# A change to a kernel

A Trainium2 kernel in raw Bass. Each change is traced through the code before it is run; then its result is given, and at the end why.

## The inputs

The reference program's inputs, by name, type and shape:

~~~text
x: float32 [32, 128, 128]
ctx_1024: float32 [32, 128, 128]
mask_Bx1xSxS2_ff0: float32 [32, 1, 128, 128]
mask_Bx1xSxS2_ik1: int32 [32, 1, 128, 128]
L0_xattn_wo_w: float32 [128, 128]
L0_xattn_wo_b: float32 [128]
L0_ffn_Wr: float32 [128, 8]
L0_ffn_br: float32 [8]
L0_ffn_W1: float32 [8, 128, 512]
L0_ffn_b1: float32 [8, 512]
L0_ffn_W2: float32 [8, 512, 128]
L0_ffn_b2: float32 [8, 128]
L1_xattn_wq: float32 [128, 128]
L1_xattn_wk: float32 [128, 128]
L1_xattn_wv: float32 [128, 128]
L1_xattn_wo: float32 [128, 128]
L1_xattn_bq: float32 [128]
L1_xattn_bk: float32 [128]
L1_xattn_bv: float32 [128]
L1_xattn_bo: float32 [128]
L1_ffn_clip_x: float32 [1]
L1_ffn_clip_down: float32 [1]
L1_ffn_w_gate: float32 [352, 128]
L1_ffn_w_up: float32 [352, 128]
L1_ffn_w_down: float32 [128, 352]
L2_xattn_Wq: float32 [128, 128]
L2_xattn_bq: float32 [128]
L2_xattn_Wk: float32 [128, 128]
L2_xattn_bk: float32 [128]
L2_xattn_Wv: float32 [128, 128]
L2_xattn_bv: float32 [128]
L2_xattn_Wo: float32 [128, 128]
L2_xattn_bo: float32 [128]
L2_ffn_slot_init: float32 [64, 128]
L2_ffn_slot_scale: float32 [64, 1]
L2_ffn_w1: float32 [64, 256]
L2_ffn_b1: float32 [64]
L2_ffn_w2: float32 [64, 64]
L2_ffn_b2: float32 [64]
L2_ffn_gru_wih: float32 [384, 128]
L2_ffn_gru_whh: float32 [384, 128]
L2_ffn_gru_bih: float32 [384]
L2_ffn_gru_bhh: float32 [384]
L2_ffn_wv: float32 [128, 128]
L2_ffn_bv: float32 [128]
L2_ffn_wo: float32 [128, 128]
L2_ffn_bo: float32 [128]
L2_ffn_tau: float32 [1]
L3_xattn_Wq: float32 [128, 1024]
L3_xattn_Wkv: float32 [128, 2048]
L3_xattn_Wout: float32 [1024, 128]
L3_xattn_bout: float32 [128]
L3_ffn_sw1: float32 [128, 256]
L3_ffn_sw2: float32 [128, 256]
L3_ffn_sw3: float32 [256, 128]
L3_ffn_ew1: float32 [8, 128, 256]
L3_ffn_ew2: float32 [8, 128, 256]
L3_ffn_ew3: float32 [8, 256, 128]
L3_ffn_rw: float32 [128, 8]
L3_ffn_rb: float32 [8]
~~~

## The kernel

This version passes the check below. Parts that the changes do not touch are left out, as marked.

~~~python
from contextlib import ExitStack
import concourse.bass as bass
import numpy as np
from concourse import mybir
F32 = mybir.dt.float32
BF16 = mybir.dt.bfloat16
F16 = mybir.dt.float16
I32 = mybir.dt.int32
ALU = mybir.AluOpType
ACT = mybir.ActivationFunctionType
AX = mybir.AxisListType.X
RMAX = bass.bass_isa.ReduceOp.max
P = 128
B, S, D = 32, 128, 128
G = 4
NG = B // G
T = G * S
H = 16
# ... lines 19 to 21 left out
BLK = 8
NU = G * H // BLK
E0, HID0 = 8, 512
C0 = HID0 // P
# ... lines 26 to 32 left out
EPS = 1e-5
MAGIC = 1.5 * 2.0 ** 23
# ... lines 35 to 41 stand in the diff
          ("wvs", 128), ("wos", 128), ("slot", 128), ("slot_scale", 1), ("rw3", E3),
          ("hm", 4), ("hms", 4), ("below", E0 * E0)]
# ... lines 44 to 54 stand in the diff
    for name, n in cols:
        out[name] = (at, n)
        at += n
# ... lines 58 to 67 stand in the diff
        def sem(name):
            return stack.enter_context(nc.semaphore(name))
        x_all = sb("x_all", [P, B, D])
        h_all = sb("h_all", [P, NG * NC1, T])
        big = sb("big", [P, max(BIG0, BIG3)])
# ... lines 73 to 81 left out
        ones = sb("ones", [P, P])
# ... lines 83 to 93 left out
        xm = sb("xm", [P, G, D])
        yTm = sb("yTm", [P, T])
# ... lines 96 to 99 left out
        yT = sb("yT", [P, T])
        qT = sb("qT", [P, T])
# ... lines 102 to 117 left out
        ctxTl = oT
        hT = sb("hT", [P, 8, T])
# ... lines 120 to 126 stand in the diff
        def W(name, p=P):
            a, n = W_AT[name]
            return w[0:p, a:a + n]
# ... lines 130 to 132 left out
        def row_bcast(name, n):
            return R(name).unsqueeze(1).to_broadcast([P, n, R_AT[name][1]])
# ... lines 135 to 142 stand in the diff
        small_loaded = sem("small_loaded")
        large_loaded = sem("large_loaded")
        out_stored = sem("out_stored")
        setup_v = sem("setup_v")
        w_rounded = sem("w_rounded")
        w_turned = sem("w_turned")
        diag_ready = sem("diag_ready")
        scales_psum = sem("scales_psum")
# ... lines 151 to 156 stand in the diff
            counted.append(s)
            return s
        group_loaded = isem("group_loaded")
        group_loaded2 = isem("group_loaded2")
        mask_loaded = isem("mask_loaded")
        class Stream:
            def __init__(self, name, x, y, yT):
                self.x, self.y, self.yT = x, y, yT
                self.x_ready = isem(f"x_ready_{name}")
                self.ln_stats = isem(f"ln_stats_{name}")
                self.ln_mean = isem(f"ln_mean_{name}")
                self.ln_var = isem(f"ln_var_{name}")
                self.ln_rstd = isem(f"ln_rstd_{name}")
                self.y_ready = isem(f"y_ready_{name}")
                self.yT_psum = isem(f"yT_psum_{name}")
                self.yT_ready = isem(f"yT_ready_{name}")
                self.st = sb(f"st_{name}", [P, G, 6])
                self.mv = sb(f"mv_{name}", [P, G, 2])
# ... lines 175 to 181 stand in the diff
        x_kept = isem("x_kept")
        x_copied = isem("x_copied")
        down_psum = isem("down_psum")
        steps = isem("steps")
        router_steps = isem("router_steps")
        def attention_sems(n):
            names = ["q_psum", "k_psum", "v_psum", "q_col", "k_col", "v_row", "v_hi", "v_rest", "v_mid", "v_ready",
                     "q_ready", "scores", "masked", "maxed", "exps", "transposed", "p_hi", "p_lo", "pv",
                     "o_read", "o_recip", "normed", "oT_psum", "oT_ready", "out_psum", "bias_added",
                     "chunk_added"]
# ... lines 192 to 199 stand in the diff
                 "aT", "gates_psum", "rz_in", "rz", "n_in", "n", "new", "newT_psum", "newT", "val_psum", "val",
                 "oT_psum", "oT", "out_psum", "bias_added"]}
        def linker(v, semaphore):
            count = [0]
            def link(m):
                count[0] += 1
                m.then_inc(semaphore, 1)
                v.wait_ge(semaphore, count[0])
            return link
        def layernorm_stats_dve(v, f, n, x_number):
            if x_number:
                v.wait_ge(f.x_ready, x_number)
            for b in range(G):
                m = v.bn_stats(f.st[:, b, :], f.x[:, b, :])
            m.then_inc(f.ln_stats, 1)
            v.wait_ge(f.ln_stats, n)
            for b in range(G):
                m = v.bn_aggr(f.mv[:, b, :], f.st[:, b, :])
            m.then_inc(f.ln_mean, 1)
            v.wait_ge(f.ln_mean, n)
            v.tensor_scalar(f.ve[:, :], f.mv[:, :, 1], EPS, None, ALU.add).then_inc(f.ln_var, 1)
# ... lines 221 to 237 left out
        def copy_yT_act(a, f, n, bank, out):
            a.wait_ge(f.yT_psum, n)
            a.activation(out, ps[:, bank, :], ACT.Copy).then_inc(f.yT_ready, 1)
        def project_k_pe(pe, s, wk, of):
            pe.matmul(ps[:, 1, :], wk, of[:, :], start=True, stop=True).then_inc(s["k_psum"], 1)
        def project_q_pe(pe, s, f, n, wq):
            pe.wait_ge(f.yT_ready, n)
            pe.matmul(ps[:, 0, :], wq, f.yT[:, :], start=True, stop=True).then_inc(s["q_psum"], 1)
# ... lines 246 to 249 left out
        def attention_pe(pe, s, k_in, before_pv, between):
# ... lines 251 to 254 left out
            for t in range(NU + 2):
                if t < NU:
# ... lines 257 to 259 left out
                    for k in range(BLK):
                        j, a = divmod(k, 2)
                        at = 32 * (2 * c + a)
# ... lines 263 to 307 left out
        def keys_act(a, s, bk):
            a.wait_ge(s["k_psum"], 1)
            a.activation(kT[:, :], ps[:, 1, :], ACT.Identity, bias=bk).then_inc(s["k_col"], 1)
# ... lines 311 to 321 left out
        def queries_act(a, s, bq):
            a.wait_ge(s["q_psum"], 1)
            a.activation(qT[:, :], ps[:, 0, :], ACT.Identity, bias=bq).then_inc(s["q_col"], 1)
        def attention_act(a, s, v_src, between):
            for t in range(NU + 2):
# ... lines 327 to 335 left out
                if t < NU:
# ... lines 337 to 339 left out
                    for k in range(BLK):
                        m = a.activation(pb[:, u % 2, k * S:(k + 1) * S], src[:, k * S:(k + 1) * S], ACT.Exp,
                                         bias=nm[:, u % 2, k:k + 1])
# ... lines 343 to 349 left out
        def values_pool(g, s, v_src):
            heads = v_src[:, :, :].rearrange("p b (h d) -> p (b h) d", h=H)
            rest = r0[:, :, :].rearrange("p b (h d) -> p (b h) d", h=H)
# ... lines 353 to 414 left out
        def router_dve(v, link, bias):
            v.wait_ge(moe["logits"], 1)
# ... lines 417 to 424 left out
            link(v.tensor_tensor(cmp_b[:, :, :], cmp_b[:, :, :],
                                 W("below").unsqueeze(1).to_broadcast([P, G, E0 * E0]), ALU.mult))
            v.tensor_tensor(lg[:, :, :], lg[:, :, :], gs[:, 0:G].unsqueeze(2).to_broadcast([P, G, E0]),
# ... lines 428 to 434 stand in the diff
            link(v.tensor_reduce(gs[:, G:2 * G], gate[:, :, :], AX, ALU.add))
            link(v.reciprocal(gs[:, 2 * G:3 * G], gs[:, G:2 * G]))
            v.tensor_tensor(gate[:, :, :], gate[:, :, :], gs[:, 2 * G:3 * G].unsqueeze(2).to_broadcast([P, G, E0]),
                            ALU.mult).then_inc(moe["gates"], 1)
            v.wait_ge(moe["gates"], 1)
        def router_act(a):
            a.wait_ge(moe["shifted"], 1)
            a.activation(gate[:, :, :], lg[:, :, :], ACT.Exp).then_inc(moe["gate_exp"], 1)
        def expert_pe(pe, e, chunks, w_out):
            if e == 0:
                pe.wait_ge(moe["shifted"], 1)
            else:
                pe.wait_ge(moe["combined"], e)
            for b in range(G):
                for c in range(chunks):
                    m = pe.matmul(ps[:, 7, b * D:(b + 1) * D], hT[:, (e * chunks + c) % 8, b * S:(b + 1) * S],
                                  w_out[:, e, c, :], start=(c == 0), stop=(c == chunks - 1))
            m.then_inc(moe["expert"], 1)
        def combine_dve(v, e, gated):
            v.wait_ge(moe["expert"], e + 1)
            if e:
                v.wait_ge(moe["combined"], e)
            for b in range(G):
                m = v.scalar_tensor_tensor(xm[:, b, :], ps[:, 7, b * D:(b + 1) * D],
                                           gate[:, b, e:e + 1] if gated else 1.0, xm[:, b, :], ALU.mult, ALU.add)
            m.then_inc(moe["combined"], 1)
        HALF0, HALF1, OUTPUT = range(3)
        def item_order(n_experts):
            order = [HALF0, HALF1]
# ... lines 464 to 476 stand in the diff
                for n in table.get((place, t), ()):
                    work(n)
            return between
        def extended(between, extra):
            def both(place, t):
# ... lines 482 to 536 stand in the diff
                sp.dma_start(w[:, :], w_d).then_inc(small_loaded, 16)
                sp.dma_start(rows[:, :], r_d.partition_broadcast(P)).then_inc(small_loaded, 16)
                for k, src in enumerate((wg_d, wu_d)):
                    for c, (at, m) in enumerate(CH1):
# ... lines 541 to 547 stand in the diff
                g.memset(ones[:, :], 1.0)
# ... lines 549 to 552 left out
                g.memset(va[:, :, :, 0, DH:DH + 1], 1.0).then_inc(setup_g, 1)
# ... lines 554 to 559 stand in the diff
                v.tensor_copy(identb[:, :], ident).then_inc(w_rounded, 1)
# ... lines 561 to 597 left out
            def _(pe):
# ... lines 599 to 618 left out
                pe.matmul(ps[:, 4, 0:3 * D], hsT[:, :], W("whh"), start=True, stop=True).then_inc(slots_psum, 1)
            @block.scalar
            def _(a):
                a.wait_ge(small_loaded, 16 * n_small)
                a.activation(sc[:, 6:7], R("clip_x"), ACT.Sigmoid)
                a.activation(sc[:, 7:8], R("clip_down"), ACT.Sigmoid)
        first, last = counted[0].num, counted[-1].num
        assert [s.num for s in counted] == list(range(first, last + 1))
        def next_iteration():
            nc.gpsimd.sem_clear(range(first, last + 1))
            nc.all_engine_barrier()
        def mask0_add(v, out, scores, b):
            return v.tensor_tensor(out, scores, mask0[:, b, :].unsqueeze(1).to_broadcast([P, BLK, S]), ALU.add)
# ... lines 632 to 635 left out
        s1 = dict(att_b, has_mask=True, has_projections=True, k_there=(att_b["k_col"], 1))
# ... lines 637 to 639 left out
        def x_group(g):
            return x_all[:, bass.ds(g * G, G), :]
        A_START, A_STEPS0, A_MID, A_STEPS1, A_END = PLAN_A
        first0 = A_START
# ... lines 644 to 650 stand in the diff
                front.x = x_group(g0)
                experts.x = x_group(g0)
            if has_1:
# ... lines 654 to 666 stand in the diff
                    if has_0:
# ... lines 668 to 677 stand in the diff
                def _(pe):
                    def items(*numbers):
                        if has_m:
                            for n in numbers:
                                experts0_pe(pe, order0[n])
                    def late_yT():
                        if has_0:
                            pe.wait_ge(s0["masked"], NU)
                        transpose_y_pe(pe, late, 1, 0)
# ... lines 687 to 706 stand in the diff
                    if has_0:
                        attention_oT_pe(pe, s0)
                    def out_0(place, t):
                        if has_0 and (place, t) == (0, 0):
                            attention_out_pe(pe, s0, W("wo0"))
                    if has_1:
                        attention_pe(pe, s1, kT, (front.x_ready, 1) if has_0 else None,
                                     extended(beside(items, order0, first1, A_STEPS1, PE_PLACES), out_0))
# ... lines 715 to 732 stand in the diff
                    def items(*numbers):
# ... lines 734 to 758 stand in the diff
                    if has_1:
# ... lines 760 to 766 stand in the diff
                        copy_yT_act(a, experts, 1, 7, yTm[:, :])
                @block.gpsimd
# ... lines 769 to 776 stand in the diff
                        g.tensor_tensor(x_group(g1), x_group(g1), row_bcast("bo1", G), ALU.add)\
                            .then_inc(s1["bias_added"], 1)
                        if has_0:
                            g.wait_ge(front.x_ready, 1)
                        values_pool(g, s1, o)
                    if has_0:
                        layernorm_pool(g, experts, 1)
                    if has_1:
                        layernorm_pool(g, late, 2)
                @block.vector
                def _(v):
                    router_link = linker(v, router_steps)
                    link = linker(v, steps)
                    def items(*numbers):
                        if has_m:
                            for n in numbers:
                                experts0_dve(v, order0[n])
                    def late_mask():
                        v.wait_ge(mask_loaded, 16)
                        link(v.tensor_scalar(mask1[:, :, :], mask1i[:, :, :], 0.0, NEG, ALU.is_equal, ALU.mult))
                        v.tensor_scalar(mask1[:, :, :], mask1[:, :, :], 100.0, None, ALU.add)
                    def late_apply():
# ... lines 799 to 826 stand in the diff
                    if has_1:
# ... lines 828 to 830 left out
                    def out_0(place, t):
                        if has_0 and (place, t) == (3, 0):
# ... lines 833 to 836 left out
                            v.scalar_tensor_tensor(x_group(g0), r0[:, :, :], 0.0, x_group(g0), ALU.max, ALU.add)\
# ... lines 838 to 859 stand in the diff
                        v.tensor_tensor(x_group(g1), tiles(4), x_group(g1), ALU.add).then_inc(late.x_ready, 1)
                        layernorm_stats_dve(v, late, 2, 1)
                        layernorm_apply_dve(v, late, 2)
                        v.wait_ge(late.y_ready, 2)
# ... lines 864 to 894 left out
        with nc.Fori(0, NG // UNROLL_B) as i:
            with nc.Block() as block:
# ... lines 897 to 930 left out
                def _(v):
                    link = linker(v, steps)
# ... lines 933 to 1066 left out
        front.x, experts.x = xg, xm
# ... lines 1068 to 1085 left out
                    def items(*numbers):
                        if experts_too:
                            for n in numbers:
                                experts3_pe(pe, order3[n], alone)
# ... lines 1090 to 1262 left out
                    def items(*numbers):
                        if experts_too:
                            for n in numbers:
                                experts3_act(a, order3[n], alone)
# ... lines 1267 to 1371 left out
                    def items(*numbers):
                        if experts_too:
                            for n in numbers:
                                experts3_dve(v, order3[n], alone)
# ... lines 1376 to 1526 left out
def kernel(**inputs):
# ... lines 1528 to 1532 left out
    def pad(v):
        return np.concatenate([v, np.zeros((P - v.shape[0], v.shape[1]), v.dtype)], axis=0)
    h_of = np.arange(P) // DH % 4
    head = (h_of[:, None] == np.arange(4)[None, :]).astype(np.float32)
# ... lines 1537 to 1543 stand in the diff
        "bq2": col(a["L2_xattn_bq"]), "bk2": col(a["L2_xattn_bk"]),
# ... lines 1545 to 1547 left out
        "slot": np.tile(a["L2_ffn_slot_init"], (2, 1)), "slot_scale": np.tile(a["L2_ffn_slot_scale"], (2, 1)),
# ... lines 1549 to 1558 left out
    def down(v, chunks):
        return v.reshape(v.shape[0], chunks, P, v.shape[2]).transpose(2, 0, 1, 3).reshape(P, -1)
# ... lines 1561 to 1566 stand in the diff
    arrays = {
# ... lines 1568 to 1574 stand in the diff
        "wg": a["L1_ffn_w_gate"], "wu": a["L1_ffn_w_up"], "wd": a["L1_ffn_w_down"],
# ... lines 1576 to 1584 left out
~~~

## The check

Each version is built for the chip and then run in the instruction-level simulator with its race detector on. The run must end, and the outputs must be finite and agree with the reference within bounds. A version can fail by a data race, a semaphore race, a deadlock, NaN or inf, wrong values, a read of memory that it has not written, or a refusal by the build. The simulator fills memory that was never written with NaN and refuses most reads of bytes that still belong to an earlier tile.

## Change 1, to the kernel above

~~~diff
--- before.py
+++ after.py
@@ -35,7 +35,7 @@
 QMAX = 127.0
 NEG = -1.0e30
 PSCALE = 2.0 ** 14
-W_COLS = [("ident", 128), ("wo0", 128), ("wr0", E0), ("b1_0", E0 * C0), ("b2_0", 128),
+W_COLS = [("ident", 128), ("wo0", 128), ("wr0", E0), ("b2_0", 128),
           ("wq1", 128), ("wk1", 128), ("wv1", 128), ("wo1", 128), ("bq1", 1), ("bk1", 1),
           ("wq2", 128), ("wk2", 128), ("wv2", 128), ("wo2", 128), ("bq2", 1), ("bk2", 1),
           ("w1x", HR), ("w1m", HR), ("w2s", SLOTS), ("b1s", 1), ("wih", 3 * D), ("whh", 3 * D),
@@ -44,11 +44,11 @@
 R_COLS = [("br0", E0), ("wo_b0", D), ("bv1", D), ("bo1", D), ("bv2", D), ("bo2", D), ("b2s", SLOTS),
           ("bih", 3 * D), ("bhh", 3 * D), ("bvs", D), ("bos", D), ("bout3", D), ("rb3", E3),
           ("clip_x", 1), ("clip_down", 1), ("tau", 1)]
-PE_PLACES = (1, 2)
-ACT_PLACES = (1, 2)
-DVE_PLACES = (1, 2)
+PE_PLACES = (1, 2, 2)
+ACT_PLACES = (1, 2, 2)
+DVE_PLACES = (1, 2, 2)
 DVE_OUTPUT_PLACE = 3
-PLAN_A = (2, (2, 1, 2, 1, 1, 2, 1, 1), 1, (1, 2, 1, 1, 2, 1, 1, 1), 0)
+PLAN_A = (0, (0, 0, 0, 2, 3, 3, 3, 3), 2, (3, 3, 3, 3, 2, 3, 3, 2), 0)
 PLAN_C = (0, (2, 2, 2, 2, 2, 1, 2, 0, 1, 1))
 def places(cols):
     at, out = 0, {}
@@ -58,10 +58,21 @@
     return out, at
 W_AT, W_N = places(W_COLS)
 R_AT, R_N = places(R_COLS)
-BIG0 = 2 * E0 * HID0
+NT = 2 * T // P + E0 - 1
+NQ = (NT + 3) // 4
+NWS = 4
+WT0 = 2 * HID0 + C0
+TURN = NWS * WT0
+TURN_T = TURN + NT * D
+BACK = TURN_T + NT * D
+CONST = BACK + 2 * G * D
+RANK_CONST = P + 16 + 4
+GATE_T = CONST + RANK_CONST
+INDEX = GATE_T + T
+BIG0 = INDEX + 48
 BIG3 = 4 * IC3 * D + 3 * (E3 + 1) * HID3
 NE3 = E3 + 1
-def build(nc, x_d, ctx_d, ctxT_d, mask0_d, mask1_d, w_d, r_d, big0_d, big3_d, wg_d, wu_d, wd_d, out_d):
+def build(nc, x_d, ctx_d, ctxT_d, mask0_d, mask1_d, w_d, r_d, rank_d, we0_d, big3_d, wg_d, wu_d, wd_d, out_d):
     with ExitStack() as stack:
         def sb(name, shape, dt=F32):
             return stack.enter_context(nc.sbuf_tensor(name, shape, dt))
@@ -120,7 +131,8 @@
         lg = sb("lg", [P, G, E0])
         cmp_a = sb("cmp_a", [P, G, E0 * E0])
         cmp_b = sb("cmp_b", [P, G, E0 * E0])
-        sel = sb("sel", [P, G, E0])
+        sel_z = sb("sel_z", [P, G + 1, E0])
+        sel = sel_z[:, 0:G, :]
         gate = sb("gate", [P, G, E0])
         gs = sb("gs", [P, 4 * G])
         ps = stack.enter_context(nc.psum_tensor("ps", [P, 8, 512], F32))
@@ -135,8 +147,24 @@
         def tiles(k, n=D):
             return ps[:, k, 0:G * n].rearrange("p (b n) -> p b n", b=G)
         ident = W("ident")
-        w1_0 = big[:, 0:E0 * HID0].rearrange("p (e c m) -> p e c m", e=E0, c=C0)
-        w2_0 = big[:, E0 * HID0:BIG0].rearrange("p (e c m) -> p e c m", e=E0, c=C0)
+        ws0 = big[:, 0:NWS * WT0].rearrange("p (s n) -> p s n", s=NWS)
+        w1_0 = ws0[:, :, 0:HID0].rearrange("p s (c m) -> p s c m", c=C0)
+        w2_0 = ws0[:, :, HID0:2 * HID0].rearrange("p s (c m) -> p s c m", c=C0)
+        b1_0 = ws0[:, :, 2 * HID0:WT0]
+        xs = big[:, TURN:TURN_T].rearrange("p (t d) -> p t d", t=NT)
+        xsT = big[:, TURN_T:BACK]
+        yg = big[:, BACK:CONST].rearrange("p (k d) -> p k d", k=2 * G)
+        tri = big[:, CONST:CONST + P]
+        iota = big[0:1, CONST + P:CONST + P + NT]
+        fills = big[:, CONST + P + 16:CONST + P + 20]
+        gateT = big[0:E0, GATE_T:GATE_T + T]
+        idx = big[:, INDEX:INDEX + 8].bitcast(I32)
+        idx_late = big[:, INDEX + 8:INDEX + 16].bitcast(I32)
+        gab = big[:, INDEX + 16:INDEX + 24]
+        gab_late = big[:, INDEX + 24:INDEX + 32]
+        tile_e = big[0:1, INDEX + 32:INDEX + 32 + NT].bitcast(I32)
+        xs_d = nc.dram_tensor("sorted_in", (NT * P, D), F32).ap()
+        ys_d = nc.dram_tensor("sorted_out", (NT * P, D), F32).ap()
         q3_w, k3_w, v3_w, o3_w = (big[:, i * IC3 * D:(i + 1) * IC3 * D].rearrange("p (c m) -> p c m", c=IC3)
                                   for i in range(4))
         f3 = big[:, 4 * IC3 * D:BIG3].rearrange("p (w e c m) -> p w e c m", w=3, e=NE3, c=C3)
@@ -151,6 +179,7 @@
         slots_ready = sem("slots_ready")
         slots_psum = sem("slots_psum")
         setup_g = sem("setup_g")
+        sorted_zero = sem("sorted_zero")
         counted = []
         def isem(name):
             s = sem(name)
@@ -175,7 +204,6 @@
                 self.ve = sb(f"ve_{name}", [P, G])
                 self.rs = sb(f"rs_{name}", [P, G])
         front = Stream("front", xg, y, yT)
-        gateT = qT[0:E0, :]
         expert_y = hT[:, 7, :].rearrange("p (b d) -> p b d", b=G)
         experts = Stream("experts", xm, expert_y, yTm)
         late = Stream("late", None, y, yT)
@@ -192,8 +220,10 @@
             return {name: isem(f"{name}_{n}") for name in names}
         att_a = attention_sems("a")
         att_b = attention_sems("b")
+        weights_loaded = [isem(f"weights_loaded_{n}") for n in range(NWS)]
         moe = {name: isem(f"moe_{name}") for name in
-               ["logits", "logit_row", "shifted", "gate_exp", "gates", "gateT_psum", "gateT", "hid_psum",
+               ["sel", "rank", "index", "tiles", "scattered", "sorted_loaded", "xT_psum", "xT", "turned_back",
+                "stored", "gathered", "first_added", "b2_added", "logits", "logit_row", "shifted", "gate_exp", "gates", "gateT_psum", "gateT", "hid_psum",
                 "hid_act", "hid_dve", "expert", "combined", "b2_psum", "silu", "gated", "gate_psum"]}
         slot = {name: isem(f"slot_{name}") for name in
                 ["hid_psum", "hid", "logits", "shifted", "exps", "alpha", "in_psum", "in_ready", "wsum", "aT_psum",
@@ -428,7 +458,8 @@
                             ALU.subtract).then_inc(moe["shifted"], 1)
             link(v.tensor_tensor(cmp_a[:, :, :], cmp_a[:, :, :], cmp_b[:, :, :], ALU.add))
             link(v.tensor_reduce(sel[:, :, :], ca, AX, ALU.add))
-            link(v.tensor_scalar(sel[:, :, :], sel[:, :, :], 2.0, None, ALU.is_lt))
+            v.tensor_scalar(sel[:, :, :], sel[:, :, :], 2.0, None, ALU.is_lt).then_inc(moe["sel"], 1)
+            v.wait_ge(moe["sel"], 1)
         def router_gates_dve(v, link):
             v.wait_ge(moe["gate_exp"], 1)
             link(v.tensor_tensor(gate[:, :, :], gate[:, :, :], sel[:, :, :], ALU.mult))
@@ -464,13 +495,34 @@
             for e in range(n_experts - 1):
                 order += [3 * (e + 1) + HALF0, 3 * e + OUTPUT, 3 * (e + 1) + HALF1]
             return order + [3 * (n_experts - 1) + OUTPUT]
-        order0, order3 = item_order(E0), item_order(NE3)
+        order3 = item_order(NE3)
+        def sorted_order():
+            order = []
+            for t in range(NT + 2):
+                if t < NT and t % 4 == 0:
+                    order.insert(max(0, len(order) - 2), ("turn", t // 4))
+                if t < NT:
+                    order.append(("hidden", t))
+                if t >= 2:
+                    order.append(("output", t - 2))
+                    if (t - 2) % 4 == 3 or t - 2 == NT - 1:
+                        order.append(("back", (t - 2) // 4))
+            return order
+        order0 = sorted_order()
+        bank0, bank0_before, last_in_bank = {}, {}, {}
+        for item in order0:
+            if item[0] in ("turn", "hidden"):
+                bank0[item] = 5 + len(bank0) % 2
+                bank0_before[item] = last_in_bank.get(bank0[item])
+                last_in_bank[bank0[item]] = item
+        def quad(q):
+            return 4 * q, min(4 * q + 4, NT)
         def beside(work, order, first, counts, places, output_place=None):
             table, n = {}, first
             for t, count in enumerate(counts):
                 at = 0
                 for i in range(count):
-                    at = max(at, output_place if order[n] % 3 == OUTPUT and output_place is not None else places[i])
+                    at = max(at, output_place if output_place is not None and order[n] % 3 == OUTPUT else places[i])
                     table.setdefault((at, t), []).append(n)
                     n += 1
             def between(place, t):
@@ -482,55 +534,163 @@
                 extra(place, t)
                 between(place, t)
             return both
-        def experts0_pe(pe, n):
-            e, kind = divmod(n, 3)
-            if kind == OUTPUT:
-                pe.wait_ge(moe["hid_act"], 2 * (e + 1))
-                pe.wait_ge(moe["hid_dve"], 2 * (e + 1))
-                expert_pe(pe, e, C0, w2_0)
-                return
-            for c in (2 * kind, 2 * kind + 1):
-                k = e * C0 + c
-                if k >= 2:
-                    pe.wait_ge(moe["hid_act" if k % 2 == 0 else "hid_dve"], k // 2)
-                pe.matmul(ps[:, 5 + k % 2, :], w1_0[:, e, c, :], yTm[:, :], start=True, stop=True)\
-                    .then_inc(moe["hid_psum"], 1)
-        def experts0_act(a, n):
-            e, kind = divmod(n, 3)
-            if kind != OUTPUT:
-                k = e * C0 + 2 * kind
-                a.wait_ge(moe["hid_psum"], k + 1)
-                if k >= 8:
-                    a.wait_ge(moe["expert"], (k - 8) // C0 + 1)
-                a.activation(hT[:, k % 8, :], ps[:, 5, :], ACT.Relu, bias=W("b1_0")[:, k:k + 1])\
-                    .then_inc(moe["hid_act"], 1)
-        def experts0_dve(v, n):
-            e, kind = divmod(n, 3)
-            if kind == OUTPUT:
-                combine_dve(v, e, True)
-                return
-            k = e * C0 + 2 * kind + 1
-            v.wait_ge(moe["hid_psum"], k + 1)
-            if k >= 8:
-                v.wait_ge(moe["expert"], (k - 8) // C0 + 1)
-            v.tensor_scalar(hT[:, k % 8, :], ps[:, 6, :], W("b1_0")[:, k:k + 1], 0.0, ALU.add, ALU.max)\
-                .then_inc(moe["hid_dve"], 1)
+        def experts0_pe(pe, item):
+            kind, n = item
+            if kind in ("turn", "hidden"):
+                before = bank0_before[item]
+                if before is None:
+                    pe.wait_ge(*((moe["gateT"], 1) if bank0[item] == 5 else (moe["b2_added"], 1)))
+                elif before[0] == "turn":
+                    pe.wait_ge(moe["xT"], before[1] + 1)
+                else:
+                    pe.wait_ge(moe["hid_act"], before[1] + 1)
+                    pe.wait_ge(moe["hid_dve"], before[1] + 1)
+            if kind == "turn":
+                first, end = quad(n)
+                if n == 0:
+                    pe.wait_ge(moe["sorted_loaded"], 16)
+                for t in range(first, end):
+                    m = pe.transpose(ps[:, bank0[item], (t - first) * P:(t - first + 1) * P], xs[:, t, :], ident)
+                m.then_inc(moe["xT_psum"], 1)
+            elif kind == "hidden":
+                pe.wait_ge(moe["xT"], n // 4 + 1)
+                pe.wait_ge(weights_loaded[n % NWS], 16 * (n // NWS + 1))
+                for c in range(C0):
+                    m = pe.matmul(ps[:, bank0[item], c * P:(c + 1) * P], w1_0[:, n % NWS, c, :],
+                                  xsT[:, n * P:(n + 1) * P], start=True, stop=True)
+                m.then_inc(moe["hid_psum"], 1)
+            elif kind == "output":
+                pe.wait_ge(moe["hid_act"], n + 1)
+                pe.wait_ge(moe["hid_dve"], n + 1)
+                if n % 4 == 0 and n:
+                    pe.wait_ge(moe["turned_back"], n // 4)
+                for c in range(C0):
+                    m = pe.matmul(ps[:, 7, (n % 4) * D:(n % 4 + 1) * D], hT[:, n % 4, c * P:(c + 1) * P],
+                                  w2_0[:, n % NWS, c, :], start=(c == 0), stop=(c == C0 - 1))
+                m.then_inc(moe["expert"], 1)
+        def experts0_act(a, item):
+            kind, n = item
+            if kind == "turn":
+                first, end = quad(n)
+                a.wait_ge(moe["xT_psum"], n + 1)
+                a.activation(xsT[:, first * P:end * P], ps[:, bank0[item], 0:(end - first) * P], ACT.Copy)\
+                    .then_inc(moe["xT"], 1)
+            elif kind == "hidden":
+                a.wait_ge(moe["hid_psum"], n + 1)
+                if n >= 4:
+                    a.wait_ge(moe["expert"], n - 3)
+                for c in range(2):
+                    m = a.activation(hT[:, n % 4, c * P:(c + 1) * P], ps[:, bank0[item], c * P:(c + 1) * P], ACT.Relu,
+                                     bias=b1_0[:, n % NWS, c:c + 1])
+                m.then_inc(moe["hid_act"], 1)
+            elif kind == "back":
+                first, end = quad(n)
+                a.wait_ge(moe["expert"], end)
+                a.activation(xs[:, first:end, :].rearrange("p t d -> p (t d)"), ps[:, 7, 0:(end - first) * D], ACT.Copy)\
+                    .then_inc(moe["turned_back"], 1)
+        def experts0_dve(v, item):
+            kind, n = item
+            if kind == "hidden":
+                v.wait_ge(moe["hid_psum"], n + 1)
+                if n >= 4:
+                    v.wait_ge(moe["expert"], n - 3)
+                for c in range(2, C0):
+                    m = v.tensor_scalar(hT[:, n % 4, c * P:(c + 1) * P], ps[:, bank0[item], c * P:(c + 1) * P],
+                                        b1_0[:, n % NWS, c:c + 1], 0.0, ALU.add, ALU.max)
+                m.then_inc(moe["hid_dve"], 1)
+        def rank_pe(pe):
+            pe.wait_ge(moe["sel"], 1)
+            pe.matmul(ps[:, 7, 0:(G + 1) * E0], tri, sel_z[:, :, :].rearrange("p b e -> p (b e)"), start=True, stop=False)
+            for b in range(G):
+                m = pe.matmul(ps[:, 7, (b + 1) * E0:(G + 1) * E0].rearrange("p (b e) -> p b e", e=E0), ones[:, :],
+                              sel_z[:, b:b + 1, :].to_broadcast([P, G - b, E0]), start=False, stop=(b == G - 1))
+            m.then_inc(moe["rank"], 1)
+        def rank_dve(v, link):
+            filled = cmp_a[:, 0, 0:4 * E0].rearrange("p (e j) -> p e j", e=E0)
+            n_tiles = cmp_a[:, 0, 32:40]
+            before = cmp_a[:, 0, 40:48]
+            after = cmp_a[:, 0, 48:56]
+            product = cmp_a[:, 1, :].rearrange("p (e f) -> p e f", e=E0)
+            pos = cmp_a[:, 2, 0:G * E0].rearrange("p (b e) -> p b e", b=G)
+            part = cmp_a[:, 2, 32:64].rearrange("p (b e) -> p b e", b=G)
+            later = cmp_a[:, 3, 0:G]
+            both = cmp_a[:, 3, G:2 * G]
+            n_before = cmp_a[0:1, 3, 16:16 + NT]
+            compared = cmp_b[0:1, 0:2, :].rearrange("p a n -> p (a n)")[:, 0:NT * E0].rearrange("p (t e) -> p t e", t=NT)
+            is_later = cmp_b[:, 2, 0:G * E0].rearrange("p (b e) -> p b e", b=G)
+            rest = cmp_b[:, 3, 0:G * E0].rearrange("p (b e) -> p b e", b=G)
+            total = ps[:, 7, G * E0:(G + 1) * E0]
+            v.wait_ge(moe["rank"], 1)
+            link(v.tensor_tensor(filled, total.unsqueeze(2).to_broadcast([P, E0, 4]),
+                                 fills.unsqueeze(1).to_broadcast([P, E0, 4]), ALU.is_gt))
+            link(v.tensor_reduce(n_tiles, filled, AX, ALU.add))
+            link(v.tensor_tensor(product, n_tiles.unsqueeze(1).to_broadcast([P, E0, E0]),
+                                 W("below").rearrange("p (e f) -> p e f", e=E0), ALU.mult))
+            link(v.tensor_reduce(before, product, AX, ALU.add))
+            link(v.scalar_tensor_tensor(pos, before.unsqueeze(1).to_broadcast([P, G, E0]), float(P),
+                                        ps[:, 7, 0:G * E0].rearrange("p (b e) -> p b e", b=G), ALU.mult, ALU.add))
+            link(v.tensor_tensor(pos, pos, sel, ALU.mult))
+            v.tensor_reduce(both, pos, AX, ALU.add)
+            link(v.tensor_reduce(later, pos, AX, ALU.max))
+            v.tensor_tensor(idx[:, 0:G], both, later, ALU.subtract)
+            v.tensor_copy(idx[:, G:2 * G], later).then_inc(moe["index"], 1)
+            link(v.tensor_tensor(after, before, n_tiles, ALU.add))
+            link(v.tensor_tensor(compared, iota.unsqueeze(2).to_broadcast([1, NT, E0]),
+                                 after[0:1, :].unsqueeze(1).to_broadcast([1, NT, E0]), ALU.is_ge))
+            link(v.tensor_reduce(n_before, compared, AX, ALU.add))
+            v.tensor_scalar(tile_e, n_before, float(E0 - 1), None, ALU.min).then_inc(moe["tiles"], 1)
+            link(v.tensor_tensor(is_later, pos, later.unsqueeze(2).to_broadcast([P, G, E0]), ALU.is_equal))
+            link(v.tensor_tensor(part, gate[:, :, :], is_later, ALU.mult))
+            v.tensor_reduce(gab[:, G:2 * G], part, AX, ALU.add)
+            link(v.tensor_tensor(rest, gate[:, :, :], part, ALU.subtract))
+            link(v.tensor_reduce(gab[:, 0:G], rest, AX, ALU.add))
         def gates_pe(pe):
-            pe.wait_ge(moe["hid_act"], 2 * E0)
+            pe.wait_ge(moe["gates"], 1)
             for b in range(G):
                 m = pe.transpose(ps[0:E0, 5, b * S:(b + 1) * S], gate[:, b, :], ident)
             m.then_inc(moe["gateT_psum"], 1)
         def gates_dve(v):
             v.wait_ge(moe["gateT_psum"], 1)
-            v.tensor_copy(gateT[:, :], ps[0:E0, 5, :]).then_inc(moe["gateT"], 1)
+            v.tensor_copy(gateT, ps[0:E0, 5, :]).then_inc(moe["gateT"], 1)
         def biases_pe(pe):
             pe.wait_ge(moe["gateT"], 1)
-            pe.wait_ge(moe["hid_dve"], 2 * E0)
             for b in range(G):
                 m = pe.matmul(ps[:, 6, b * D:(b + 1) * D], gateT[:, b * S:(b + 1) * S], W("b2_0", E0),
                               start=True, stop=True)
             m.then_inc(moe["b2_psum"], 1)
-        n_small, n_large = 9, 2
+        def scatter_pool(g):
+            g.wait_ge(moe["index"], 1)
+            for k in range(2 * G):
+                g.indirect_dma_start(xs_d, bass.IndirectOffsetOnAxis(ap=idx[:, k:k + 1], axis=0),
+                                     expert_y[:, k % G, :], None).then_inc(moe["scattered"], 16)
+        def gather_pool(g):
+            for k in range(2 * G):
+                g.indirect_dma_start(yg[:, k, :], None, ys_d,
+                                     bass.IndirectOffsetOnAxis(ap=idx_late[:, k:k + 1], axis=0))\
+                    .then_inc(moe["gathered"], 16)
+        def sorted_sp(sp, gathers):
+            def load(t):
+                e = sp.value_load(tile_e[:, t:t + 1], min_val=0, max_val=E0 - 1)
+                sp.dma_start(ws0[:, t % NWS, :], we0_d[bass.ds(e, 1), :, :].rearrange("e p n -> p (e n)"))\
+                    .then_inc(weights_loaded[t % NWS], 16)
+            sp.wait_ge(moe["tiles"], 1)
+            for t in range(NWS):
+                load(t)
+            sp.wait_ge(moe["scattered"], 16 * 2 * G)
+            sp.dma_start(xs[:, :, :], xs_d.rearrange("(t p) d -> p t d", p=P)).then_inc(moe["sorted_loaded"], 16)
+            if gathers:
+                sp.wait_ge(moe["gathered"], 16 * 2 * G)
+            for t in range(NT):
+                if t + NWS < NT:
+                    sp.wait_ge(moe["expert"], t + 1)
+                    load(t + NWS)
+                if t % 4 == 3 or t == NT - 1:
+                    first, end = quad(t // 4)
+                    sp.wait_ge(moe["turned_back"], t // 4 + 1)
+                    sp.dma_start(ys_d.rearrange("(t p) d -> p t d", p=P)[:, first:end, :], xs[:, first:end, :])\
+                        .then_inc(moe["stored"], 16)
+            sp.wait_ge(moe["stored"], 16 * NQ)
+        n_small, n_large = 9, 3
         with nc.Block() as block:
             @block.sync
             def _(sp):
@@ -541,7 +701,9 @@
                         sp.dma_start(hT[0:m, 3 * k + c, 0:D], src[at:at + m, :]).then_inc(small_loaded, 16)
                 sp.dma_start(hT[:, 6, 0:FF1], wd_d).then_inc(small_loaded, 16)
                 sp.dma_start(x_all[:, :, :], x_d.rearrange("b s d -> s b d")).then_inc(large_loaded, 16)
-                sp.dma_start(big[:, 0:BIG0], big0_d).then_inc(large_loaded, 16)
+                sp.dma_start(big[:, CONST:CONST + RANK_CONST], rank_d).then_inc(large_loaded, 16)
+                sp.wait_ge(sorted_zero, 1)
+                sp.dma_start(xs_d.rearrange("(t p) d -> p t d", p=P), xs[:, :, :]).then_inc(large_loaded, 16)
                 sp.wait_ge(large_loaded, 16 * n_large)
             @block.gpsimd
             def _(g):
@@ -554,6 +716,8 @@
             @block.vector
             def _(v):
                 link = linker(v, setup_v)
+                v.memset(sel_z[:, :, :], 0.0)
+                v.memset(xs[:, :, :], 0.0).then_inc(sorted_zero, 1)
                 v.memset(gsc[:, :], 0.0)
                 v.memset(usc[:, :], 0.0)
                 v.wait_ge(small_loaded, 16 * n_small)
@@ -644,7 +808,7 @@
         first_mid = first0 + sum(A_STEPS0)
         first1 = first_mid + A_MID
         first_end = first1 + sum(A_STEPS1)
-        assert first_end + A_END == 3 * E0 and A_START >= 2
+        assert first_end + A_END == len(order0)
         def iteration_a(g0, gm, g1):
             has_0, has_m, has_1 = g0 is not None, gm is not None, g1 is not None
             if has_0:
@@ -654,13 +818,12 @@
                 late.x = x_group(g1)
             def in_attention(table):
                 def extra(place, t):
-                    if has_1 and (place, t) in table:
+                    if (place, t) in table:
                         table[(place, t)]()
                 return extra
             def without_attention(table):
-                if has_1:
-                    for key in table:
-                        table[key]()
+                for key in table:
+                    table[key]()
             with nc.Block() as block:
                 @block.sync
                 def _(sp):
@@ -668,10 +831,14 @@
                         sp.dma_start(ctxT[:, :], ctxT_d[:, bass.ds(g0 * T, T)]).then_inc(group_loaded, 16)
                         sp.dma_start(ctx[:, :, :], ctx_rows[:, bass.ds(g0 * G, G), :]).then_inc(group_loaded, 16)
                         sp.dma_start(mask0[:, :, :], mask0_rows[:, bass.ds(g0 * G, G), :]).then_inc(group_loaded, 16)
-                        sp.wait_ge(group_loaded, 48)
                     if has_1:
                         sp.dma_start(mask1i[:, :, :], mask1_rows[:, bass.ds(g1 * G, G), :]).then_inc(mask_loaded, 16)
                         sp.dma_start(ctxTl[:, :], ctxT_d[:, bass.ds(g1 * T, T)]).then_inc(group_loaded2, 16)
+                    if has_m:
+                        sorted_sp(sp, has_1)
+                    if has_0:
+                        sp.wait_ge(group_loaded, 48)
+                    if has_1:
                         sp.wait_ge(group_loaded2, 16)
                         sp.wait_ge(mask_loaded, 16)
                 @block.tensor
@@ -687,20 +854,25 @@
                     def late_k():
                         pe.wait_ge(group_loaded2, 16)
                         project_k_pe(pe, s1, W("wk1"), ctxTl)
-                    late_work = {(1, NU): late_yT, (2, NU): late_k,
-                                 (1, NU + 1): lambda: project_q_pe(pe, s1, late, 1, W("wq1"))}
+                    late_work = {}
+                    if has_m:
+                        late_work.update({(0, 0): lambda: gates_pe(pe), (0, 1): lambda: biases_pe(pe)})
+                    if has_1:
+                        late_work.update({(1, NU): late_yT, (2, NU): late_k,
+                                          (1, NU + 1): lambda: project_q_pe(pe, s1, late, 1, W("wq1"))})
                     if has_m:
                         router_pe(pe, W("wr0"))
-                    items(0)
                     if has_0:
                         transpose_y_pe(pe, front, 1, 4)
-                    items(*range(1, first0))
+                    if has_m:
+                        rank_pe(pe)
+                    items(*range(first0))
                     if has_0:
                         attention_pe(pe, s0, ctxT, (front.yT_ready, 1),
                                      extended(beside(items, order0, first0, A_STEPS0, PE_PLACES), in_attention(late_work)))
                     else:
+                        without_attention(late_work)
                         items(*range(first0, first_mid))
-                        without_attention(late_work)
                     if has_1:
                         project_v_pe(pe, s1, W("wv1"), ctxTl)
                     items(*range(first_mid, first1))
@@ -715,18 +887,13 @@
                     else:
                         out_0(0, 0)
                         items(*range(first1, first_end))
-                    items(*range(first_end, 3 * E0))
-                    if has_m:
-                        gates_pe(pe)
+                    items(*range(first_end, len(order0)))
                     if has_1:
                         attention_oT_pe(pe, s1)
-                    if has_m:
-                        biases_pe(pe)
-                    if has_1:
                         attention_out_pe(pe, s1, W("wo1"))
                     if has_0:
                         if has_m:
-                            pe.wait_ge(moe["combined"], E0)
+                            pe.wait_ge(moe["turned_back"], NQ)
                         transpose_y_pe(pe, experts, 1, 7)
                 @block.scalar
                 def _(a):
@@ -734,25 +901,23 @@
                         if has_m:
                             for n in numbers:
                                 experts0_act(a, order0[n])
-                    late_work = {(2, NU): lambda: copy_yT_act(a, late, 1, 0, yT[:, :]),
-                                 (0, NU + 1): lambda: keys_act(a, s1, W("bk1")),
-                                 (2, NU + 1): lambda: queries_act(a, s1, W("bq1"))}
-                    if has_m:
-                        a.activation(xm[:, :, :], x_group(gm), ACT.Copy).then_inc(experts.x_ready, 1)
-                    items(0)
+                    late_work = {}
+                    if has_1:
+                        late_work.update({(2, NU): lambda: copy_yT_act(a, late, 1, 0, yT[:, :]),
+                                          (0, NU + 1): lambda: keys_act(a, s1, W("bk1")),
+                                          (2, NU + 1): lambda: queries_act(a, s1, W("bq1"))})
                     if has_0:
                         copy_yT_act(a, front, 1, 4, qT[:, :])
-                    items(1)
                     if has_m:
                         router_act(a)
-                    items(*range(2, first0))
+                    items(*range(first0))
                     if has_0:
                         a.wait_ge(group_loaded, 48)
                         attention_act(a, s0, ctx, extended(beside(items, order0, first0, A_STEPS0, ACT_PLACES),
                                                            in_attention(late_work)))
                     else:
+                        without_attention(late_work)
                         items(*range(first0, first_mid))
-                        without_attention(late_work)
                     items(*range(first_mid, first1))
                     if has_0:
                         attention_out_act(a, s0)
@@ -760,7 +925,7 @@
                         attention_act(a, s1, o, beside(items, order0, first1, A_STEPS1, ACT_PLACES))
                     else:
                         items(*range(first1, first_end))
-                    items(*range(first_end, 3 * E0))
+                    items(*range(first_end, len(order0)))
                     if has_1:
                         attention_out_act(a, s1)
                     if has_0:
@@ -769,8 +934,13 @@
                 def _(g):
                     if has_0:
                         layernorm_pool(g, front, 1)
+                    if has_1:
+                        gather_pool(g)
+                    if has_0:
                         g.wait_ge(group_loaded, 48)
                         values_pool(g, s0, ctx)
+                    if has_m:
+                        scatter_pool(g)
                     if has_1:
                         layernorm_pool(g, late, 1)
                         g.wait_ge(late.y_ready, 1)
@@ -799,28 +969,49 @@
                         if has_0:
                             v.wait_ge(front.yT_psum, 1)
                         layernorm_apply_dve(v, late, 1)
-                    late_work = {(3, NU - 4): late_mask, (3, NU - 3): lambda: layernorm_stats_dve(v, late, 1, 0),
-                                 (3, NU - 2): late_apply}
+                    def gather_added():
+                        v.wait_ge(moe["gathered"], 16 * 2 * G)
+                        for b in range(G):
+                            m = v.scalar_tensor_tensor(x_group(g1)[:, b, :], yg[:, b, :], gab_late[:, b:b + 1],
+                                                       x_group(g1)[:, b, :], ALU.mult, ALU.add)
+                        m.then_inc(moe["first_added"], 1)
+                        v.wait_ge(moe["first_added"], 1)
+                        for b in range(G):
+                            m = v.scalar_tensor_tensor(x_group(g1)[:, b, :], yg[:, G + b, :], gab_late[:, G + b:G + b + 1],
+                                                       x_group(g1)[:, b, :], ALU.mult, ALU.add)
+                        m.then_inc(moe["combined"], 1)
+                        v.wait_ge(moe["combined"], 1)
+                    def ranks():
+                        rank_dve(v, router_link)
+                        gates_dve(v)
+                    def biases():
+                        v.wait_ge(moe["b2_psum"], 1)
+                        v.tensor_tensor(x_group(gm), tiles(6), x_group(gm), ALU.add).then_inc(moe["b2_added"], 1)
+                    late_work = {}
+                    if has_m:
+                        late_work.update({(1, 0): ranks, (1, 1): biases})
+                    if has_1:
+                        late_work.update({(3, NU - 5): late_mask, (3, NU - 4): gather_added,
+                                          (3, NU - 3): lambda: layernorm_stats_dve(v, late, 1, 0),
+                                          (3, NU - 2): late_apply})
                     if has_0:
                         layernorm_stats_dve(v, front, 1, 0)
                         layernorm_apply_dve(v, front, 1)
-                    items(0, 1)
                     if has_m:
-                        v.wait_ge(experts.x_ready, 1)
                         router_dve(v, router_link, "br0")
                     if has_0:
                         queries_dve(v, s0, front.yT_ready, 1, W("hm"))
                     if has_m:
                         router_gates_dve(v, router_link)
-                    items(*range(2, first0))
+                    items(*range(first0))
                     if has_0:
                         v.wait_ge(group_loaded, 48)
                         attention_dve(v, s0, mask0_add, False, extended(
-                            beside(items, order0, first0, A_STEPS0, DVE_PLACES, DVE_OUTPUT_PLACE),
+                            beside(items, order0, first0, A_STEPS0, DVE_PLACES),
                             in_attention(late_work)))
                     else:
+                        without_attention(late_work)
                         items(*range(first0, first_mid))
-                        without_attention(late_work)
                     if has_1:
                         queries_dve(v, s1, s1["q_col"], 1, W("hms"))
                     items(*range(first_mid, first1))
@@ -838,22 +1029,23 @@
                                 .then_inc(front.x_ready, 1)
                     if has_1:
                         attention_dve(v, s1, mask1_clip, True,
-                                      extended(beside(items, order0, first1, A_STEPS1, DVE_PLACES, DVE_OUTPUT_PLACE), out_0))
+                                      extended(beside(items, order0, first1, A_STEPS1, DVE_PLACES), out_0))
                     else:
                         out_0(3, 0)
                         items(*range(first1, first_end))
-                    items(*range(first_end, 3 * E0))
+                    items(*range(first_end, len(order0)))
                     if has_0:
                         v.wait_ge(front.x_ready, 1)
                         layernorm_stats_dve(v, experts, 1, 0)
                     if has_m:
-                        gates_dve(v)
+                        v.wait_ge(moe["scattered"], 16 * 2 * G)
                     if has_0:
                         layernorm_apply_dve(v, experts, 1)
                     if has_m:
-                        v.wait_ge(moe["b2_psum"], 1)
-                        v.wait_ge(moe["combined"], E0)
-                        v.tensor_tensor(x_group(gm), tiles(6), xm[:, :, :], ALU.add)
+                        if has_1:
+                            v.wait_ge(moe["combined"], 1)
+                        v.tensor_copy(idx_late, idx)
+                        v.tensor_copy(gab_late, gab)
                     if has_1:
                         v.wait_ge(s1["bias_added"], 1)
                         v.wait_ge(s1["out_psum"], 1)
@@ -1537,7 +1729,7 @@
     below = np.tile((np.arange(E0)[None, :] < np.arange(E0)[:, None]).astype(np.float32).reshape(1, -1), (P, 1))
     parts = {
         "ident": np.eye(P, dtype=np.float32), "wo0": a["L0_xattn_wo_w"].T, "wr0": a["L0_ffn_Wr"],
-        "b1_0": a["L0_ffn_b1"].reshape(E0 * C0, P).T, "b2_0": pad(a["L0_ffn_b2"]),
+        "b2_0": pad(a["L0_ffn_b2"]),
         "wq1": a["L1_xattn_wq"].T, "wk1": a["L1_xattn_wk"].T, "wv1": a["L1_xattn_wv"].T, "wo1": a["L1_xattn_wo"].T,
         "bq1": col(a["L1_xattn_bq"]), "bk1": col(a["L1_xattn_bk"]),
         "wq2": a["L2_xattn_Wq"], "wk2": a["L2_xattn_Wk"], "wv2": a["L2_xattn_Wv"], "wo2": a["L2_xattn_Wo"],
@@ -1561,6 +1753,7 @@
     def across(v):
         return v.transpose(1, 0, 2).reshape(P, -1)
     inner = IC3 * P
+    steps = np.concatenate([np.arange(16), P * np.arange(4)]).astype(np.float32)
     e_in1 = np.concatenate([a["L3_ffn_ew1"], a["L3_ffn_sw1"][None]])
     e_in2 = np.concatenate([a["L3_ffn_ew2"], a["L3_ffn_sw2"][None]])
     e_out = np.concatenate([a["L3_ffn_ew3"], a["L3_ffn_sw3"][None]])
@@ -1568,7 +1761,9 @@
         "x": a["x"], "ctx": a["ctx_1024"], "ctxT": a["ctx_1024"].reshape(B * S, D).T,
         "mask0": a["mask_Bx1xSxS2_ff0"].reshape(B, S, S), "mask1": a["mask_Bx1xSxS2_ik1"].reshape(B, S, S),
         "w": pack(parts, W_COLS, P), "rows": pack(rows, R_COLS, 1).reshape(-1),
-        "big0": np.concatenate([across(a["L0_ffn_W1"]), down(a["L0_ffn_W2"], C0)], axis=1),
+        "rank": np.concatenate([np.triu(np.ones((P, P), np.float32), 1), np.tile(steps, (P, 1))], axis=1),
+        "we0": np.concatenate([a["L0_ffn_W1"], a["L0_ffn_W2"].reshape(E0, C0, P, D).transpose(0, 2, 1, 3)
+                               .reshape(E0, P, -1), a["L0_ffn_b1"].reshape(E0, C0, P).transpose(0, 2, 1)], axis=2),
         "big3": np.concatenate([a["L3_xattn_Wq"], a["L3_xattn_Wkv"][:, :inner], a["L3_xattn_Wkv"][:, inner:],
                                 down(a["L3_xattn_Wout"][None], IC3), across(e_in1), across(e_in2),
                                 down(e_out, C3)], axis=1),
~~~

### Trace

1. The hunks in order:
   - `W_COLS`/`R_COLS`: drops `b1_0`. `PE_PLACES`/`ACT_PLACES`/`DVE_PLACES` become (1, 2, 2), and `PLAN_A` is new.
   - Sizes: `NT`, `NWS`, `WT0` and the offsets up to `BIG0`. New inputs `rank_d` and `we0_d`.
   - Buffers: `sel_z`; views of `big` (`ws0`, `xs`, `xsT`, `yg`, `tri`, `iota`, `idx`, `gab`, `tile_e`); DRAM `xs_d` and `ys_d`; `gateT` moves out of `qT`.
   - Semaphores: `sorted_zero`, `weights_loaded`, and 13 more `moe` names.
   - Router: `sel` gains its own increment.
   - `order0` becomes tuples, with `bank0` choosing bank 5 or 6.
   - `experts0_*`, `rank_*`, `scatter_pool`, `gather_pool` and `sorted_sp` are new.
   - Setup: the `big0` load becomes the `rank_d` load, and `xs_d` is zeroed.
   - `iteration_a`: late-work tables, and removed waits on `experts.x_ready` and `combined`.
   - Host arrays: `rank` and `we0`.

2. Sizes. `NT` = 1024/128+7 = 15, `NQ` = 4, `WT0` = 1028, `TURN` = 4112, `TURN_T` = 6032, `BACK` = 7952, `CONST` = 8976, `RANK_CONST` = 148, `GATE_T` = 9124, `INDEX` = 9636, `BIG0` = 9684. No views overlap. `tile_e` ends at column 9636+47 = 9683, inside `big`. `BIG0` grows by 1492 words, but whether `big` grows depends on constants left out, so no total can be formed.

3. Plan. There are 15 hidden, 15 output, 4 turn and 4 back items: 38. `PLAN_A` gives 0+14+2+22+0 = 38, so the assertion holds. No count exceeds three places. In `beside`, `order[n] % 3` is evaluated only when an output place is given, and the tuple calls give none.

4. Does the ranking compute valid rows? `tri` is strictly upper, so `lhsT.T @ rhs` counts earlier selected rows. The `ones` matmuls for b=0 to 3 add block b to columns from (b+1)*8 to 39. Columns 32 to 39 hold totals, the extra zero block coming from the setup memset of `sel_z`. `fills` = 0, 128, 256, 384 gives the tile count, and `below` gives exclusive tile sums. `later` is the maximum position and `both - later` is the other. The maximum row is below 1920. A true position of 0 is harmless, because the second expert starts at row 128 or later. The indices hold.

5. Scratch. `filled`, `n_tiles`, `before` and `after` occupy columns 0 to 55 of row 0 of `cmp_a`. Rows 1, 2 and 3 are separate. `compared` uses 120 of 128 words. Each dependent operation comes after a `link` that covers what it reads. `idx` is read again only after `scattered` reaches 128, itself behind `index`.

6. DRAM rows. Is any row read before being written? Setup stores zeros from `xs` into all 1920 rows after `sorted_zero`, and `n_large` = 3 covers the three loads. Later unused rows are stale but finite. `ys_d` receives all 15 tiles before the next gather. `sorted_sp` waits `gathered` for 128 before overwriting it, and waits `stored` for 64 before the iteration ends. The Trainium skill (DMA) says the full count is what shows landed data, and these are full totals.

7. Weights. Slot 0 carries tiles 0, 4, 8 and 12. `load(4)` waits `expert` 1, which PE raises after `hid_act` 1 and `hid_dve` 1, so matrices and biases in the slot are free. PE waits 16, 32, 48, 64. The host order in `we0` (W1, W2 by chunk, b1 transposed) matches `w1_0`, `w2_0` and `b1_0`.

8. Could the order hang? The beginning is turn0, h0, h1, h2, o0, turn1, h3, o1, h4, o2, h5, o3, back0, h6, o4. h4 needs `load(4)`, hence o0, which is earlier. o4 needs `turned_back` 1 from back0, which needs o3. h8 needs `load(8)`, which SP reaches after `turned_back` 1 and `expert` 5. The tail h14, o12, o13, o14, back3 follows the same rule. In the final stage without `has_0`, DVE runs `ranks` before `gather_added`, and Pool's scatter precedes `layernorm_pool(late, 1)`. No cycle appears in printed lines. The positions of places inside attention are left out.

9. Lifetimes in SBUF. `hT[:, n % 4]` is rewritten from n=4 only after `expert` n-3. `expert_y` is slot 7, which the experts no longer touch; DVE waits for `scattered` before the next `layernorm_apply_dve`. back0 overwrites `xs` tiles 0 to 3 only after `expert` 4, behind turn0 on PE. The removed `experts.x_ready` wait went with the copy to `xm`, which this path no longer reads.

10. PSUM handover from PE. Gates use bank 5 and biases bank 6. turn0 waits `gateT` and h0 waits `b2_added`. h1 in bank 5 waits `xT` 1; h2 in bank 6 waits both `hid_act` 1 and `hid_dve` 1. Bank 7 outputs stop at each quad until `turned_back`. PE writes are therefore ordered against readers.

11. Do the two readers of a hidden bank exclude each other? ACT runs `a.wait_ge(moe["hid_psum"], n + 1)` and then reads `ps[:, bank0[item], c * P:(c + 1) * P]` for c = 0, 1. DVE runs `v.wait_ge(moe["hid_psum"], n + 1)` and then reads the same `bank0[item]` for c = 2, 3. For h0 both wait for the value 1 and read bank 6, columns 0–255 and 256–511, on all 128 partitions. For n ≥ 4 the extra wait is the same `expert` n-3 on both sides. No wait on ACT names `hid_dve`, and none on DVE names `hid_act`.

12. Removed form: ACT read `ps[:, 5, :]` and DVE read `ps[:, 6, :]`, so the banks were separate. The Trainium skill (PSUM) states that ScalarE and VectorE accesses to one bank and quadrant collide at disjoint columns too, reads against reads included. Middle tile h7 (bank 5) and last tile h14 repeat the pattern. Whether the detector reports two reads is not printed; the access pair itself is unordered.

13. Remaining: `gather_added` orders its two passes with `first_added`. Pool DMAs write distinct rows. The new DVE operations have at most one PSUM input. Nothing else fails.

14. Weighing: indices, DRAM contents, weights and order all close. What stays open is step 11, an unordered ACT and DVE use of one PSUM bank for each of the 15 hidden tiles, released by the same semaphore value. The forecast is a bank conflict, tempered by the chance that reads against reads are not flagged, in which case the version would pass.

Verdict before the run: it fails with a data race (chance of passing: 45 in 100).

### Result

The version failed with a data race.

~~~text
PsumBankConflict: PSUM bank conflict (core 0): Activation READ(ps) and the earlier DVE READ(ps) both use PSUM bank 6, partitions 0-31, and nothing orders them: the earlier instruction is DVE instruction #216 and engine Activation is only synchronized with DVE instructions through #213.
Prior Instruction I-2038 : DVE TensorScalarPtr out=[dt.float32@hT_set+384:[[4096, 128], [1, 128]]] in=[dt.float32@ps_set+3456:[[4096, 128], [1, 128]], dt.float32@big_set+1027:[[11008, 128], [1, 1]], 0] op0=AluOpType.add reverse0=False op1=AluOpType.max reverse1=False apply_transpose=False is_tensor_scalar_addr=False is_scalar_tensor_tensor=False is_tensor_tensor_scan=False negate_second_output=False  update:S[moe_hid_dve]++1
Current Instruction I-1757 : ACT Activation wait:S[moe_hid_psum]>=1 out=[dt.float32@hT_set:[[4096, 128], [1, 128]]] in=[dt.float32@ps_set+3072:[[4096, 128], [1, 128]], dt.float32@big_set+1024:[[11008, 128], [1, 1]], 1, 0] func=ActivationFunctionType.Relu 
~~~

## Trying a fix

Step 11 found this: I-1757 (ACT, `ps_set+3072`, chunk 0) and I-2038 (DVE, `ps_set+3456`, chunk 3) read bank 6, with ACT synchronized only through #213, not #216. One reading engine per tile suffices; alternating whole tiles adds no ACT–DVE wait inside the unprinted attention order.

~~~diff
--- before.py
+++ after.py
@@ -544,6 +544,5 @@
                     pe.wait_ge(moe["xT"], before[1] + 1)
                 else:
-                    pe.wait_ge(moe["hid_act"], before[1] + 1)
-                    pe.wait_ge(moe["hid_dve"], before[1] + 1)
+                    pe.wait_ge(moe["hid_dve" if before[1] % 2 else "hid_act"], before[1] // 2 + 1)
             if kind == "turn":
                 first, end = quad(n)
@@ -561,6 +560,5 @@
                 m.then_inc(moe["hid_psum"], 1)
             elif kind == "output":
-                pe.wait_ge(moe["hid_act"], n + 1)
-                pe.wait_ge(moe["hid_dve"], n + 1)
+                pe.wait_ge(moe["hid_dve" if n % 2 else "hid_act"], n // 2 + 1)
                 if n % 4 == 0 and n:
                     pe.wait_ge(moe["turned_back"], n // 4)
@@ -576,9 +574,9 @@
                 a.activation(xsT[:, first * P:end * P], ps[:, bank0[item], 0:(end - first) * P], ACT.Copy)\
                     .then_inc(moe["xT"], 1)
-            elif kind == "hidden":
+            elif kind == "hidden" and n % 2 == 0:
                 a.wait_ge(moe["hid_psum"], n + 1)
                 if n >= 4:
                     a.wait_ge(moe["expert"], n - 3)
-                for c in range(2):
+                for c in range(C0):
                     m = a.activation(hT[:, n % 4, c * P:(c + 1) * P], ps[:, bank0[item], c * P:(c + 1) * P], ACT.Relu,
                                      bias=b1_0[:, n % NWS, c:c + 1])
@@ -591,9 +589,9 @@
         def experts0_dve(v, item):
             kind, n = item
-            if kind == "hidden":
+            if kind == "hidden" and n % 2 == 1:
                 v.wait_ge(moe["hid_psum"], n + 1)
                 if n >= 4:
                     v.wait_ge(moe["expert"], n - 3)
-                for c in range(2, C0):
+                for c in range(C0):
                     m = v.tensor_scalar(hT[:, n % 4, c * P:(c + 1) * P], ps[:, bank0[item], c * P:(c + 1) * P],
                                         b1_0[:, n % NWS, c:c + 1], 0.0, ALU.add, ALU.max)
~~~

ACT reads the eight even tiles and DVE the seven odd ones. PE waits for the owner's count, `n // 2 + 1`, before the output matmuls and before reusing a bank, so readers of successive tiles in one bank are ordered through PE. No new cross-engine dependency or space is added. The new risk is a miscounted wait. A second fault in left-out attention or router lines could still show and weighs more. Chance of passing: 66 in 100.

The patched version failed with a semaphore race.

~~~text
SemaphoreRace: Pool (I-4228) drains, which waits for semaphore $206 moe_scattered to reach 256, the software DGE's count for the DMAs it queued on it, but the semaphore is at 128 after being decremented or cleared without a dma_reset: on hardware Pool is still waiting (dma_reset the semaphore before clearing it).
~~~

### A second try, on top of the first

The first fault, the bank conflict, is no longer reported; another that it hid now shows. `scatter_pool` queues `2 * G` = 8 indirect DMAs from Pool, each adding 16, so one iteration gives 128. `moe["scattered"]` comes from `isem`, so it is in `counted` and `next_iteration` clears it. The software DGE keeps its own count: after a second scatter it expects 256, while the cleared semaphore stands at 128. Pool I-4228 would therefore still wait in its drain. The new Pool DMAs set this off, since the clear is unchanged. `gather_pool` makes the same slip on `moe["gathered"]`. The software count must be reset with the clear, as the message asks. `next_iteration` covers both semaphores and keeps every per-iteration wait value of 128.

~~~diff
--- before.py
+++ after.py
@@ -788,4 +788,5 @@
         assert [s.num for s in counted] == list(range(first, last + 1))
         def next_iteration():
+            nc.gpsimd.dma_reset(range(first, last + 1))
             nc.gpsimd.sem_clear(range(first, last + 1))
             nc.all_engine_barrier()
~~~

Pool resets its software counts for the same contiguous range just before clearing it, so each later drain should expect 128 again. Scatters and gathers are waited for at 128 by DVE or SP within their iteration, so none should be pending. The risks are that `dma_reset` does not take a range as `sem_clear` does, that it objects to semaphores used by other queues, or that a later fault was hidden. The message's own wording supports the call. Chance of passing: 66 in 100.

The patched version passed the check.

The run confirms both cures in the simulator; the patched version was not run on a chip. The tile split gives up ACT and DVE working on halves of one hidden tile. `dma_reset` covers the whole `counted` range, wider than the two semaphores that Pool's DMAs raise. Without its own run, the `moe["gathered"]` half is not proven necessary. The first forecast was right that a second fault could still show, but the lines that set it off, in `scatter_pool` and `next_iteration`, are printed. The risks that the second forecast named did not come about. The calls of `next_iteration` are in left-out lines, so that it runs between two scatters rests on the message, which reports the semaphore as cleared.

## Why change 1 failed

The rule that decides the first fault is on the Trainium skill's PSUM page: ScalarE and VectorE may not use one bank in one quadrant unordered, reads against reads included, and disjoint columns do not help. Before the change the bank kept them apart, with `ps[:, 5, :]` on ACT and `ps[:, 6, :]` on DVE.

A chip would be harmed too when the reads overlap, and one semaphore value releases both: the page measured `PSUM_COLLISION`, status 1004 and wrong read data for this pairing. This kernel was not run there.

The second fault's rule comes from the second message: the software DGE counts what Pool queued on a semaphore, and clearing the semaphore leaves that count standing; the cure that the message names is a `dma_reset` before the clear. Before the change, the printed lines of this stage loaded through `sp.dma_start` and queued no DMA from Pool on a cleared semaphore.

The trace in hindsight. Steps 11 and 12 decided the first fault. Recounted: 38 items, `BIG0` 9684, turn0 in bank 5, h0 in 6, h7 and h14 in 5.

The first message settles the doubt of step 12, since two reads are flagged, and that of step 2: the stride 11008 of `big_set` exceeds 9684, so `BIG3` sets the size and `big` does not grow.

Step 13's "Nothing else fails" is false: the second fault was there. Step 14's statement that the version would pass if two reads were not flagged is false for the same reason. Step 5 used the total of `scattered` and step 6 that of `gathered` within one iteration, which hold, but no step followed them across `next_iteration`. Step 8 left the places inside attention open; the patched version ran to its end with them.

To carry over. When a change splits one PSUM bank's columns between ScalarE and VectorE, check that waits order one engine's access before the other's, directly or through a third engine, as the patch does through PE; a shared wait on the matmul does not order the two against each other, and two reads in one bank and quadrant already conflict. When it queues DMAs from Pool on a semaphore that is cleared per iteration, check for a `dma_reset` before the clear.
